# A change to a kernel

A Trainium2 kernel in raw Bass. Each change is traced through the code before it is run; then its result is given, and at the end why.

## The inputs

From the reference program:

~~~python
kernel_name = 'mk_conv_preact_d4_conv_nchw16_02b452'
~~~

The reference program's inputs, by name, type and shape:

~~~text
x: float32 [4, 16, 512, 512]
L0_conv_blk1_w1: float32 [1, 3, 5, 5]
L0_conv_blk1_b1: float32 [1]
L0_conv_blk1_w2: float32 [1, 3, 5, 5]
L0_conv_blk1_b2: float32 [1]
L0_conv_blk1_w3: float32 [1, 3, 5, 5]
L0_conv_blk1_b3: float32 [1]
L0_conv_blk1_a: float32 []
L0_conv_blk1_b: float32 []
L0_conv_blk1_c: float32 []
L0_conv_blk2_w1: float32 [1, 3, 5, 5]
L0_conv_blk2_b1: float32 [1]
L0_conv_blk2_w2: float32 [1, 3, 5, 5]
L0_conv_blk2_b2: float32 [1]
L0_conv_blk2_w3: float32 [1, 3, 5, 5]
L0_conv_blk2_b3: float32 [1]
L0_conv_blk2_a: float32 []
L0_conv_blk2_b: float32 []
L0_conv_blk2_c: float32 []
L1_conv_weight_int8: float32 [16, 16, 3, 3]
L1_conv_scale_weight: float32 [16]
L1_conv_bias: float32 [16]
L3_conv_w_real: float32 [16, 16, 3, 3]
L3_conv_w_imag: float32 [16, 16, 3, 3]
L3_conv_b_real: float32 [16]
L3_conv_b_imag: float32 [16]
~~~

## The kernel

This version passes the check below. Parts that the changes do not touch are left out, as marked.

~~~python
from contextlib import ExitStack
from dataclasses import dataclass
import numpy as np
import concourse.bass as bass
from concourse import mybir
F32 = mybir.dt.float32
F16 = mybir.dt.float16
ALU = mybir.AluOpType
ACT = mybir.ActivationFunctionType
AX = mybir.AxisListType
NB, NC, NH, NW = 4, 16, 512, 512
PAD = 8
# ... lines 13 to 16 left out
DX = [-8, -4, -2, -1, 0, 1, 2, 4, 8]
GS = 32.0
YS = 1024.0
WS = 1024.0
NPIX = 2 * NH * NW
MAGIC = 12582912.0
def split16(a):
    hi = a.astype(np.float16)
    return hi, (a - hi.astype(np.float64)).astype(np.float16)
def constants():
# ... lines 27 to 30 left out
        h8, s = ((1, 0), (0, 0), (1, 1), (0, 1))[row // 8 + 1]
        v8 = row + 8 * h8 - 16 * s
        return 8 * (2 * v8 + chan % 2) + 4 * s + 2 * h8 + chan // 2
    sel = np.zeros((27, 3, 32, 128), np.float32)
    for var, bk in enumerate((0, 8, 31)):
        for v in range(16):
            for m in range(2):
# ... lines 38 to 49 stand in the diff
    th = 2 * np.pi / NW
    for p in range(128):
        r, ch = p // 16, p % 16
        rep[ch, p] = 1
        pt[p, r] = 1
        pt[p, 8 + ch // 2] = 1
        pt[p, 16 + ch // 2] = 64 * 512.0 / NPIX
# ... lines 57 to 64 left out
    hs = 8 * np.arange(64)[None, :] + (np.arange(128) // 16)[:, None]
    chs = np.stack([np.cos(th * hs), np.sin(th * hs)], 1).astype(np.float32)
    c["chs"] = np.stack([chs, np.roll(chs, 64, 0)], 1)
    w = np.arange(NW)
    wp = np.stack([w[0::2], w[1::2]])
    c["cs"] = np.stack([np.cos(th * wp), np.sin(th * wp)]).astype(np.float32)
    n = np.arange(NW)
    kern = np.zeros(NW)
    for j in range(1, NW // 2):
        kern += 2.0 / NW * np.sin(th * j * n)
    kern[0::2] = 0
    hil = np.zeros((128, 2, 2, 260))
    for pi in range(2):
        for k in range(2):
            win = 2 * (128 * k + np.arange(128)) + pi
            wout = 2 * np.arange(256) + 1 - pi
            hil[:, pi, k, :256] = WS * kern[(wout[None, :] - win[:, None]) % NW]
            hil[:, pi, k, 256] = WS / NW * np.sin(th * win)
            hil[:, pi, k, 257] = WS * 2 / NW
            hil[:, pi, k, 258] = -WS / NW * np.cos(th * win)
            hil[:, pi, k, 259] = -WS / NW * np.sin(th * win)
    c["hil"] = np.stack(split16(hil), 1)
    phi = np.zeros((48, 64, 128))
    for o in range(16):
        for r in range(8):
            hh = 8 * np.arange(64) + r
            phi[o, :, r * 16 + o] = -16
            phi[16 + o, :, r * 16 + o] = -16 * np.cos(th * hh)
            phi[32 + o, :, r * 16 + o] = -16 * np.sin(th * hh)
    hi, lo = split16(phi)
    c["phi"] = np.concatenate([hi, hi, lo[16:48]])
    c["id16"] = np.eye(128, dtype=np.float16)
    c["id32"] = np.eye(128, dtype=np.float32)
    c["band"] = (np.abs(np.arange(144)[None, :] - 8 - np.arange(128)[:, None]) <= 8).astype(np.float16)
# ... lines 99 to 111 left out
        self.sem, self.n = sem, 0
# ... lines 113 to 116 left out
def dram(t, off, ap):
    return bass.AP(tensor=t.tensor, offset=t.offset + off, ap=ap)
def over(t, dims):
    return bass.AP(tensor=t.tensor, offset=t.offset, ap=[list(t.ap[0])] + dims)
# ... lines 121 to 134 left out
        sb = self.sb
        self.ones = sb(top, "ones", [128, 128], F32)
        self.pt = sb(top, "pt", [128, 64], F32)
        self.cscale = sb(top, "cscale", [128, 2], F32)
        self.cbias = sb(top, "cbias", [128, 2], F32)
# ... lines 140 to 153 left out
    def sb(self, ctx, name, shape, dt):
        return ctx.enter_context(self.nc.sbuf_tensor(name, shape, dt))
    def ps(self, ctx, name, shape, dt=F32):
        return ctx.enter_context(self.nc.psum_tensor(name, shape, dt))
    def sem(self, name):
        return self.top.enter_context(self.nc.semaphore(name))
# ... lines 160 to 162 left out
        self.sem = sem
# ... lines 164 to 166 left out
    def step(self, v, ins):
        self.tick(ins)
        v.wait_ge(self.sem, self.tick.n)
        return self.tick.n
# ... lines 171 to 179 left out
def root_step(s, ch_sem, at, s_root, ve, sq):
    s.wait_ge(ch_sem, at)
    s.activation(sq, ve, ACT.Sqrt).then_inc(s_root, 1)
def inverse(v, ch, s_root, n_root, tot, c2, col):
    at = ch.step(v, v.tensor_scalar(c2[:, 1:2], tot, 1e-30, None, ALU.max))
    v.wait_ge(s_root, n_root)
    ch.step(v, v.reciprocal(c2[:, 3:4], c2[:, 2:3]))
    ch.step(v, v.tensor_scalar(col[:, 0:1], c2[:, 3:4], WS, None, ALU.mult))
    ch.step(v, v.reciprocal(col[:, 1:2], col[:, 0:1]))
    return at
def spread_v(v, ch, K, mv, psum, n, s_pe, base):
# ... lines 191 to 193 left out
    ch.step(v, v.tensor_tensor(d, mv[:, :, 0], K.mean[:, 0:n], ALU.subtract))
    ch.step(v, v.tensor_tensor(d, d, d, ALU.mult))
    marks.append(ch.step(v, v.tensor_tensor(d, d, mv[:, :, 1], ALU.add)))
# ... lines 197 to 199 left out
def spread_p(p, ch_sem, marks, K, mv, psum, n, s_pe):
    p.wait_ge(ch_sem, marks[0])
    p.matmul(psum[:, 0:n], K.ones[:, :], mv[:, :, 0], start=True, stop=True).then_inc(s_pe, 1)
    p.wait_ge(ch_sem, marks[1])
    p.matmul(psum[:, 0:n], K.ones[:, :], K.f_t[0][:, 0:n], start=True, stop=True).then_inc(s_pe, 1)
def own(v, ch, K, dst, tab, tmp):
# ... lines 206 to 209 left out
    ch.step(v, v.tensor_reduce(dst, tv, AX.X, ALU.add))
def layer0(K):
    nc, a, k, top = K.nc, K.a, K.k, K.top
    sb, ps, sem = K.sb, K.ps, K.sem
    xs, ys, x, x1 = K.xs, K.ys, K.x, K.x1
    f_t, rstd, ones, pt = K.f_t, K.rstd, K.ones, K.pt
    cscale, cbias, wq, swq, gm, vm, sv, blhs = K.cscale, K.cbias, K.wq, K.swq, K.gm, K.vm, K.sv, K.blhs
    NU = NB * 16
    NG = 8 * NB
    with ExitStack() as ctx:
        xin = [sb(ctx, f"a_x{i}", [128, 2, 2048], F32) for i in range(2)]
        h = sb(ctx, "a_hl", [128, 8, 2, PW], F16)
        wc = [sb(ctx, f"wc{i}", [128, 2, 2, 3, 9, 32], F16) for i in range(2)]
# ... lines 223 to 235 left out
        tt_ = [sb(ctx, f"c_t{i}", [128, 512], F32) for i in range(3)]
        chs = sb(ctx, "w_chs", [128, 2, 2, 64], F32)
        mw = [sb(ctx, f"w_mw{i}", [128, 2, n], F32) for i, n in enumerate((48, 80))]
        mwh = [sb(ctx, f"w_mwh{i}", [128, 2, n], F16) for i, n in enumerate((48, 80))]
        wt = [sb(ctx, f"w_wt{i}", [128, 1792], F16) for i in range(2)]
        yt = [sb(ctx, f"c_y{i}", [128, 4, 2, PW], F16) for i in range(2)]
# ... lines 242 to 256 stand in the diff
        pp = ps(ctx, "c_p", [128, 4, 512])
        pq = ap[:, 16:512]
        w_ld, w_p, w_rt, w13_ld, w13_p, w13_rt, a_v = (sem(n) for n in ("w0_ld", "w0_p", "w0_rt", "w13_ld", "w13_p", "w13_rt", "a_v"))
        a_ld = [sem(f"a_ld{i}") for i in range(2)]
        a_sd, a_bn, a_p, a_rt, a_g, a_hi, a_lo, a_pad, w_sw = (sem("a_" + n) for n in ("sd", "bn", "p", "rt", "g", "hi", "lo", "pad", "sw"))
        c_ld = [sem(f"c_ld{i}") for i in range(2)]
        c_yd = [sem(f"c_yd{i}") for i in range(2)]
# ... lines 264 to 270 stand in the diff
        def place(u):
            blk, r = divmod(u, NU)
            b, q = divmod(r, 16)
            return blk, b, q // 2, q % 2
        def stage_of(u, g):
            nxt, half = (u + 1) // 2 + 2, u % 2
            return (nxt, (g + 2) % 4) if nxt < NG and g // 2 == half else (None, None)
        def rows(t, u, m, row, chan):
            blk, b, p, half = place(u)
            return dram(t, b * NC * NH * NW + (2 * p + m) * chan + 256 * half * row, [[row, 64], [64 * row, 4], [1, NW]])
        def pair(b, g, slot=0, bk=0):
            return ((b * 9 + g) * 16 * 2 + slot) * CP + bk * RW
        def n_xs(i):
            return 16 * sum(2 + (r % 8 in (0, 7)) for r in range(i))
        def n_ys(u):
            return 16 * sum(8 + 4 * (place(r)[2] in (0, 7)) for r in range(u % 2, u, 2))
        def n_win(u):
            return 32 * sum(1 + (place(r)[2] == 0) for r in range(u % 2, u + 1, 2))
        def table_of(u):
            return u - 8 if 0 <= u - 8 < 64 else None
        def xwin(u):
            return xin[u % 2][:, 0, :].rearrange("p (g w) -> p g w", w=NW)
# ... lines 293 to 298 stand in the diff
        with nc.Block() as block:
            @block.vector
            def _(v):
                def v0(i):
                    v.wait_ge(a_ld[i % 2], 128 * (i // 2 + 1))
                    for j in range(8):
                        v.bn_stats(ast[:, j, :], xin[i % 2][:, j // 4, 512 * (j % 4):512 * (j % 4) + 512]).then_inc(a_bn, 1)
                    v.wait_ge(a_bn, 8 * (i + 1))
                    mark["m", i] = ch.step(v, v.bn_aggr(am[:, 0, :], ast[:, :, :].rearrange("p a b -> p (a b)")))
                def v1(i):
                    v.wait_ge(a_p, 2 * i + 1)
                    ch.step(v, v.tensor_scalar(amm[:, 0:1], ap[:, 0:1], 1.0 / 128, None, ALU.mult))
                    ch.step(v, v.tensor_tensor(d0, am[:, :, 0], amm[:, 0:1], ALU.subtract))
                    mark["d", i] = ch.step(v, v.scalar_tensor_tensor(d0, d0, d0, am[:, :, 1], ALU.mult, ALU.add))
                def v2(i):
                    v.wait_ge(a_p, 2 * i + 2)
                    ch.step(v, v.tensor_scalar(f_t[1][:, 0:1], ap[:, 1:2], 1.0 / 128, None, ALU.mult))
                    mark["rt", i] = root(v, ch, a_rt, i + 1, ve, sq, r0, t0, f_t[1][:, 0:1], rstd[:, 0:1], EPS5)
                    ch.step(v, v.tensor_scalar(amm[:, 1:2], rstd[:, 0:1], GS, None, ALU.mult))
                    xv = xin[i % 2][:, :, :].rearrange("p c n -> p (c n)")
                    v.tensor_scalar(xv, xv, amm[:, 0:1], amm[:, 1:2], ALU.subtract, ALU.mult).then_inc(a_g, 1)
                    v.wait_ge(a_g, i + 1)
                def v3(i):
                    xr, (hi, lo) = views(i)
                    v.wait_ge(a_hi, i + 1)
# ... lines 324 to 352 stand in the diff
                    return ch.step(v, v.tensor_tensor(o, i0, i1, op))
                def ts(o, i0, s, op=ALU.mult, s2=None, op2=None):
                    if op2 is None:
                        return ch.step(v, v.tensor_scalar(o, i0, s, s2, op))
                    return ch.step(v, v.tensor_scalar(o, i0, s, s2, op, op2))
                def six(u_r, u_i, outs):
                    ts(outs[0], u_r[:, :, 1], 1.0)
                    ts(outs[1], u_i[:, :, 1], -1.0)
                    tt(outs[2], u_r[:, :, 0], u_r[:, :, 2], ALU.add)
                    tt(outs[3], u_i[:, :, 0], u_i[:, :, 2], ALU.add)
                    ts(outs[3], outs[3], -1.0)
                    tt(outs[4], u_i[:, :, 0], u_i[:, :, 2], ALU.subtract)
                    tt(outs[5], u_r[:, :, 0], u_r[:, :, 2], ALU.subtract)
                def channel_weights():
# ... lines 367 to 371 left out
                    for ro in range(8):
                        for ky in range(3):
                            ri = ro + ky - 1
                            if 0 <= ri < 8:
                                dst = qf[:, :, 16 * ro:16 * ro + 16]
                                ch.step(v, v.scalar_tensor_tensor(dst, rq[:, ky], pt[:, ri:ri + 1], dst, ALU.mult, ALU.add))
                    ch.step(v, v.tensor_copy(wq[:, 0], qf[:, :, :]))
                    ch.step(v, v.tensor_tensor(wq[:, 1], qf[:, :, :], wq[:, 0], ALU.subtract))
                    ch.step(v, v.memset(qf[:, :, :], 0.0))
                    for s_, to, ky in ((0, 0, 0), (1, 112, 2)):
                        q0, q2 = qf[:, 0, to:to + 16], qf[:, 1, to:to + 16]
                        ts(q0, rq[:, ky, 0], pt[:, 40 + s_:41 + s_])
                        ch.step(v, v.scalar_tensor_tensor(q0, rq[:, ky, 1], pt[:, 42 + s_:43 + s_], q0, ALU.mult, ALU.add))
                        ts(q2, rq[:, ky, 2], pt[:, 40 + s_:41 + s_])
                    ch.step(v, v.tensor_copy(K.whq[:, 0], qf[:, 0:2]))
                    ch.step(v, v.tensor_tensor(K.whq[:, 1], qf[:, 0:2], K.whq[:, 0], ALU.subtract))
                    ts(ur[:, 0], rr[:, 1], 1.0)
                    tt(ur[:, 1], rr[:, 0], rr[:, 2], ALU.add)
                    tt(ur[:, 2], rj[:, 0], rj[:, 2], ALU.subtract)
                    ts(ui[:, 0], rj[:, 1], 1.0)
                    tt(ui[:, 1], rj[:, 0], rj[:, 2], ALU.add)
                    tt(ui[:, 2], rr[:, 2], rr[:, 0], ALU.subtract)
# ... lines 394 to 397 left out
                    mark["g3"] = ch.step(v, v.tensor_reduce(c2b[:, 0:1], tfb[:, :], AX.X, ALU.add))
                def scaled_weights():
# ... lines 400 to 419 left out
                    tt(vm[:, 1], vf[:, :, :], vm[:, 0], ALU.subtract)
                    ts(blhs[:, :], blhs[:, :], sv[0:2, 0:1], ALU.mult, GS, ALU.mult)
                    ts(sv[:, 1:2], sv[:, 1:2], 1.0 / GS)
                    v.wait_ge(w_c, 16)
                def table(ht, z):
# ... lines 425 to 428 left out
                    v.scalar_tensor_tensor(m0, src[1], chs[:, z, 0, ht:ht + 1], src[0], ALU.mult, ALU.add).then_inc(w_f, 1)
                    v.wait_ge(w_f, w0 + 1)
                    v.scalar_tensor_tensor(m1, src[2], chs[:, z, 1, ht:ht + 1], m0, ALU.mult, ALU.add).then_inc(w_f, 1)
                    v.wait_ge(w_f, w0 + 2)
                    if ht:
                        v.wait_ge(w_t, 6 * (ht - 1) + 2 + 4 * z)
                    v.tensor_copy(mwh[z][:, 0], mw[z][:, 1]).then_inc(w_f, 1)
                    v.wait_ge(w_f, w0 + 3)
                    v.tensor_tensor(mwh[z][:, 1], mw[z][:, 1], mwh[z][:, 0], ALU.subtract).then_inc(w_f, 1)
                def halves(u, g):
                    n = 4 * u + g
                    y, tl = yt[u % 2], tt_[n % 3]
                    hi, lo = y[:, g, 0, PAD:PAD + NW], y[:, g, 1, PAD:PAD + NW]
# ... lines 442 to 444 left out
                    v.tensor_scalar(hi, tl[:, :], YS, None, ALU.mult).then_inc(c_hi, 1)
                    v.wait_ge(c_hi, n + 1)
                    v.scalar_tensor_tensor(lo, tl[:, :], YS, hi, ALU.mult, ALU.subtract).then_inc(c_lo, 1)
                def total(u, g):
                    blk, b, p, half = place(u)
# ... lines 450 to 453 left out
                    v.tensor_tensor(xw[:, g, :], tl[:, :], xw[:, g, :], ALU.add).then_inc(c_lo, 1)
# ... lines 455 to 458 left out
                def extremes(u):
                    blk, b, p, half = place(u)
                    r = u - NU
                    flat = xwin(u).rearrange("p g w -> p (g w)")
                    v.tensor_reduce(K.x1max[:, r:r + 1], flat, AX.X, ALU.max).then_inc(c_mm, 1)
                    v.tensor_reduce(K.x1min[:, r:r + 1], flat, AX.X, ALU.min).then_inc(c_mm, 1)
                    if half == 1:
                        v.wait_ge(c_bn, 4 * (r + 1))
                        v.bn_aggr(K.mv1[:, r // 2, :], st[:, :, :].rearrange("p a b -> p (a b)")).then_inc(c_ag, 1)
# ... lines 468 to 479 stand in the diff
                    for g in range(4):
                        i, s = stage_of(u, g)
                        if i is not None:
                            (v0, v1, v2, v3)[s](i)
                        if (u, g) == (2, 3):
                            channel_weights()
# ... lines 486 to 489 left out
                        if table_of(u) is not None and g % 2 == 0:
                            table(table_of(u), g // 2)
                        (total if blk else halves)(u, g)
                    if blk:
                        extremes(u)
            @block.tensor
            def _(p):
                def p0(i):
                    p.wait_ge(a_v, mark["m", i])
                    p.matmul(ap[:, 0:1], ones[:, :], am[:, :, 0], start=True, stop=True).then_inc(a_p, 1)
                def p1_(i):
                    p.wait_ge(a_v, mark["d", i])
                    p.matmul(ap[:, 1:2], ones[:, :], d0, start=True, stop=True).then_inc(a_p, 1)
                def products(u, g):
                    blk, b, pr, half = place(u)
                    n = 4 * u + g
                    pg, buf, wu = pp[:, n % 4, :], win[half], wc[pr % 2]
# ... lines 507 to 512 left out
                    for di, dx in enumerate(DX):
                        for z, (wl, xl) in enumerate(((0, 0), (0, 1), (1, 0))):
                            for j in range(4):
                                bk = 4 * g + j
                                var = 0 if (half, bk) == (0, 0) else (2 if (half, bk) == (1, 15) else 1)
                                t = p.matmul(
                                    pg[32 * j:32 * j + 32, :], wu[:, blk, wl, var, di, :],
                                    buf[:, bk, xl * PW + PAD + dx:xl * PW + PAD + dx + NW],
# ... lines 521 to 542 stand in the diff
                for u in range(2 * NU):
                    for g in range(4):
                        i, s = stage_of(u, g)
                        products(u, g)
                        if s == 0:
                            p0(i)
                        if s == 1:
                            p1_(i)
                        if (u, g) == (2, 2):
                            p.wait_ge(w13_ld, 160)
                            p.wait_ge(a_v, mark["v", 2])
                            p.matmul(pq[:, 0:432], rep[:, :], w16[:, :, :].rearrange("p j n -> p (j n)"), start=True, stop=True).then_inc(w13_p, 1)
                        if (u, g) == (3, 1):
                            p.wait_ge(a_v, mark["g3"])
                            p.wait_ge(a_v, mark["v", 3])
                            p.matmul(pq[:, 0:1], ones[:, :], c2b[:, 0:1], start=True, stop=True).then_inc(w13_p, 1)
            @block.scalar
            def _(s):
                def hi(i):
# ... lines 562 to 565 left out
                    s.activation(hi_, xr, ACT.Copy).then_inc(a_hi, 1)
                def evict(u, g):
                    blk, b, _, half = place(u)
                    n = 4 * u + g
                    s.wait_ge(c_pe, n + 1)
                    if n >= 3:
# ... lines 572 to 583 stand in the diff
                        i, st_ = stage_of(u, g)
                        if st_ == 2:
                            root_step(s, a_v, mark["rt", i], a_rt, ve, sq)
                        if (u, g) == (4, 3):
                            root_step(s, a_v, mark["sv"], w13_rt, c2b[:, 1:2], c2b[:, 2:3])
                        evict(u, g)
                        if st_ == 2:
                            hi(i)
            @block.gpsimd
            def _(q):
                def mirror(i):
                    hv = h[:, :, :, :].rearrange("p r l w -> p (r l) w")
                    q.wait_ge(a_lo, i + 1)
                    for to, fr in pads:
                        q.tensor_copy(hv[:, :, to], hv[:, :, fr]).then_inc(a_pad, 1)
                def table(ht, z):
                    wx = wt[ht % 2][:, 384 * z:384 * z + 384].rearrange("p (l f r o) -> p l f r o", l=2, f=3, o=16)
                    mt = wt[ht % 2][:, 768:1792].rearrange("p (l f r o) -> p l f r o", l=2, f=4, o=16)
                    q.wait_ge(w_f, 8 * ht + 4 * z + 4)
                    if ht >= 2 and z == 0:
                        q.wait_ge(w_td[ht % 2], 16 * (ht // 2))
                    for l in range(2):
                        row = over(pt[:, 28:32], [[0, 3], [1, 4], [0, 16]])
                        if z == 0:
                            q.tensor_tensor(wx[:, l], over(mwh[0][:, l, :], [[16, 3], [0, 4], [1, 16]]), row, ALU.mult).then_inc(w_t, 1)
                            continue
                        q.tensor_tensor(wx[:, l], over(mwh[1][:, l, :], [[32, 3], [0, 4], [1, 16]]), row, ALU.mult).then_inc(w_t, 1)
                        q.tensor_tensor(mt[:, l], over(mwh[1][:, l, 16:80], [[16, 4], [0, 8], [1, 16]]),
                                        over(pt[:, 32:40], [[0, 4], [1, 8], [0, 16]]), ALU.mult).then_inc(w_t, 1)
                mirror(0)
                mirror(1)
                for u in range(2 * NU):
                    for g in range(4):
# ... lines 617 to 619 left out
                        if table_of(u) is not None and g % 2 == 0:
                            table(table_of(u), g // 2)
                    if u < NU:
                        hv = yt[u % 2][:, :, :, :].rearrange("p r l w -> p (r l) w")
                        q.wait_ge(c_lo, 4 * u + 4)
                        for to, fr in pads:
                            q.tensor_copy(hv[:, :, to], hv[:, :, fr]).then_inc(c_pad, 1)
            @block.sync
            def _(e):
                def load_x(i):
                    b, g = divmod(i, 8)
                    if i >= 2:
                        e.wait_ge(a_lo, i - 1)
                    for c, r in ((c, r) for c in range(2) for r in range(4)):
                        e.dma_start(xin[i % 2][:, c, NW * r:NW * r + NW],
                                    dram(x, ((b * NC + 2 * g + c) * NH + 16 * r) * NW, [[NW, 16], [64 * NW, 8], [1, NW]])).then_inc(a_ld[i % 2], 16)
                def store_xs(i):
                    b, g = divmod(i, 8)
                    e.wait_ge(a_pad, 2 * (i + 1))
                    for c, gp, slot in [(0, g, 1), (1, g + 1, 0)] + [(1, 0, 0)] * (g == 0) + [(0, 8, 1)] * (g == 7):
                        e.dma_start(dram(xs, pair(b, gp, slot), [[VP, 16], [4 * RW, 8], [1, 4 * RW]]),
                                    h[:, 4 * c:4 * c + 4].rearrange("p r l w -> p (r l w)")).then_inc(a_sd, 16)
                def load(u):
                    blk, b, p, half = place(u)
# ... lines 644 to 650 stand in the diff
                        e.wait_ge(c_yd[0], n_ys(r))
                        e.wait_ge(c_yd[1], n_ys(r + 1))
                    else:
                        e.wait_ge(a_sd, n_xs(8 * b + min(7, p + 1) + 1))
                    for gp in (0, 1) if p == 0 else (p + 1,):
                        for h8 in range(2):
                            e.dma_start(win[half][gp % 2 + 2 * h8:128:4].rearrange("p k w -> p (k w)"),
                                        dram(src, pair(b, gp, 0, 16 * half) + h8 * (8 * VP - RW), [[CP, 16], [RW, 2], [1, 16 * RW]])).then_inc(c_ld[half], 16)
# ... lines 659 to 667 left out
                def store_y(u):
                    blk, b, p, half = place(u)
                    e.wait_ge(c_pad, 2 * (u + 1))
                    for j in (0, 2, 1, 3):
                        y = yt[u % 2][32 * j:32 * j + 32].rearrange("p r l w -> p r (l w)")
                        for m, gp, slot in [(0, p, 1), (1, p + 1, 0)] + [(1, 0, 0)] * (p == 0) + [(0, 8, 1)] * (p == 7):
                            e.dma_start(dram(ys, pair(b, gp, slot, 16 * half + j), [[VP, 16], [4 * RW, 4], [1, RW]]), y[m::2]).then_inc(c_yd[u % 2], 16)
                def store_x1(u):
                    e.wait_ge(c_lo, 4 * u + 4)
                    blk, b, p, half = place(u)
                    for m, z in ((m, z) for m in range(2) for z in range(2)):
# ... lines 679 to 692 stand in the diff
                e.dma_start(w16[:, 0, :].rearrange("i (o t) -> i o t", o=16), a["L1_conv_weight_int8"].rearrange("o i y x -> i o (y x)")).then_inc(w13_ld, 16)
                for j, nm in ((1, "L3_conv_w_real"), (2, "L3_conv_w_imag")):
                    e.dma_start(w16[:, j, :], a[nm].rearrange("i o y x -> i (o y x)")).then_inc(w13_ld, 16)
                for nm, j in (("L1_conv_scale_weight", 0), ("L1_conv_bias", 1)):
                    e.dma_start(swq[:, j:j + 1], dram(a[nm], 0, [[0, 8], [1, 16], [1, 1]])).then_inc(w13_ld, 16)
                e.dma_start(K.bf[:, :], dram(a["L1_conv_bias"], 0, [[0, 128], [1, 16]])).then_inc(w13_ld, 16)
                e.dma_start(chs[:, :, :, :], k["chs"]).then_inc(w_c, 16)
                e.wait_ge(a_v, mark["blhs"])
                for j, nm in enumerate(("L3_conv_b_real", "L3_conv_b_imag")):
                    e.dma_start(blhs[j:j + 1, 0:16], a[nm].rearrange("(p n) -> p n", p=1)).then_inc(w13_ld, 16)
# ... lines 703 to 711 stand in the diff
                for u in range(2 * NU):
                    blk, b, p, half = place(u)
                    nxt = (u + 1) // 2 + 2
                    for g in range(4):
                        i, s = stage_of(u, g)
                        if s == 3:
# ... lines 718 to 722 left out
                    if blk:
# ... lines 724 to 726 left out
                    if table_of(u) is not None:
                        ht = table_of(u)
                        e.wait_ge(w_t, 6 * (ht + 1))
                        e.dma_start(K.wtab[ht], wt[ht % 2][:, :]).then_inc(w_td[ht % 2], 16)
                    if half == 0 and nxt + 2 < NG:
                        load_x(nxt + 2)
# ... lines 733 to 735 left out
def layer1(K, F):
    nc, k = K.nc, K.k
    sb, ps, sem = K.sb, K.ps, K.sem
    f_t, rstd, mean, ones, pt = K.f_t, K.rstd, K.mean, K.ones, K.pt
# ... lines 740 to 743 left out
    with ExitStack() as ctx:
# ... lines 745 to 755 left out
        p1 = pp[:, 0, :]
        xin = [sb(ctx, f"d_x{i}", [128, 4, NW], F32) for i in range(NXD)]
        tq = [sb(ctx, f"d_t{i}", [128, 4, NW], F32) for i in range(NR)]
        qt = [sb(ctx, f"d_q{i}", [128, 4, NW + 2], F16) for i in range(NQ)]
        hq = [sb(ctx, f"d_h{i}", [128, 2, NW + 2], F16) for i in range(3)]
        sx = sb(ctx, "d_sx", [128, 4, NW], F32)
        sq_ = sb(ctx, "d_sq", [128, 4, NW + 2], F16)
# ... lines 763 to 771 left out
        ch = Chain(d_v)
        mark = {}
        with nc.Block() as block:
            @block.vector
            def _(v):
                def close(n):
# ... lines 778 to 780 left out
                    v.scalar_tensor_tensor(xj, pp[:, 4 * (i % 2) + j, :], sm[:, 3:4], xj, ALU.mult, ALU.add).then_inc(d_x, 1)
# ... lines 782 to 858 left out
            def _(p):
# ... lines 860 to 883 left out
                p.transpose(p1[0:64, 0:128], mx[:, :, :].rearrange("p a b -> p (a b)"), id32[:, :]).then_inc(d_p, 1)
                p.wait_ge(d_v, mark["mxd"])
                p.matmul(p1[:, 0:64], ones[0:64, :], mxd[:, :], start=True, stop=True).then_inc(d_p, 1)
# ... lines 887 to 890 left out
                for m in ("own1", "own2"):
                    p.wait_ge(d_v, mark[m])
                    p.matmul(p1[:, 0:32], ones[:, :], f_t[0][:, 0:32], start=True, stop=True).then_inc(d_p, 1)
            @block.scalar
            def _(s):
                def seam():
                    s.wait_ge(d_sl, 128)
                    s.wait_ge(d_v, mark["seam"])
                    s.activation(sx[:, :, :], sx[:, :, :], ACT.Identity, bias=qv[:, 1:2], scale=qv[:, 0:1]).then_inc(d_sn, 1)
# ... lines 900 to 902 left out
                    s.activation(sq_[:, :, 1:NW + 1], sx[:, :, :], ACT.Identity, bias=down[:, 0:1]).then_inc(d_sc, 1)
                def scale_in(i):
# ... lines 905 to 908 left out
                    s.activation(tq[i % NR][:, :, :], xin[i % NXD][:, :, :], ACT.Identity, bias=qb[:, b:b + 1], scale=qr[:, b:b + 1]).then_inc(d_n, 1)
# ... lines 910 to 934 left out
            def _(q):
# ... lines 936 to 944 left out
            def _(e):
# ... lines 946 to 956 left out
                def load_seams():
                    e.wait_ge(d_z, 1)
                    for b in range(NB):
                        for s_, row, j in ((0, 127, 1), (1, 0, 0)):
                            e.dma_start(sx[32 * b + 16 * s_:32 * b + 16 * s_ + 16, j:j + 3, :].rearrange("p a w -> p (a w)"),
                                        dram(K.x1[b], (row * NC * 4 + s_) * NW, [[4 * NW, 16], [1, 3 * NW]])).then_inc(d_sl, 16)
                def halo(i):
# ... lines 964 to 976 left out
                    for z in range(2):
                        for t in range(2):
                            for s_, src in enumerate((above, below)):
                                p0 = 64 * z + 32 * t + 16 * s_
# ... lines 981 to 986 left out
                e.dma_start(F.cs[:, :, :, :], dram(k["cs"], 0, [[0, 128], [1, 1024]])).then_inc(F.sem, 16)
# ... lines 988 to 1000 left out
def layer2(K):
    nc, k = K.nc, K.k
    sb, ps, sem = K.sb, K.ps, K.sem
# ... lines 1004 to 1007 left out
    with ExitStack() as ctx:
# ... lines 1009 to 1014 left out
        v0 = [sb(ctx, f"e_v0{i}", [128, NW], F32) for i in range(2)]
# ... lines 1016 to 1019 left out
        pv = ps(ctx, "e_pv", [128, 4, 512])
# ... lines 1021 to 1024 left out
        e_c, e_v, e_p, e_rt, e_g, e_hi, e_lo, e_pv, e_vh, e_v0, e_v0l, e_vl, e_po, e_x, e_bn, e_ag, e_pm, e_mo = (
            sem("e_" + n) for n in ("c", "v", "p", "rt", "g", "hi", "lo", "pv", "vh", "v0", "v0l", "vl", "po", "x", "bn", "ag", "pm", "mo"))
        ch = Chain(e_v)
        mark = {}
        def cols(j):
            return max(0, 128 * j - 8), min(512, 128 * j + 136)
        with nc.Block() as block:
            @block.vector
            def _(v):
                def first(i):
                    for wb in range(1, 4):
                        n = 4 * i + wb
                        v.wait_ge(e_vh, n + 1)
                        v.scalar_tensor_tensor(vl[i % 2][:, 1, wb, :], pv[:, wb, :], 1.0 / 17, vl[i % 2][:, 0, wb, :], ALU.mult, ALU.subtract).then_inc(e_vl, 1)
                def second(i):
                    xi, s = xin[i % NXE], st[i % 2]
                    for hb in range(4):
                        n = 4 * i + hb
                        v.wait_ge(e_po, n + 1)
                        v.scalar_tensor_tensor(xi[:, hb, :], po[:, n % 3, :], 1.0 / (17 * GS), xi[:, hb, :], ALU.mult, ALU.add).then_inc(e_x, 1)
# ... lines 1045 to 1053 left out
                v3, v2 = nb[:, :].rearrange("p (b c) -> p b c", c=NC), nb[:, :].rearrange("p (t c) -> p t c", c=2)
# ... lines 1055 to 1079 left out
            def _(p):
# ... lines 1081 to 1130 left out
            def _(s):
                def prepare(i):
# ... lines 1133 to 1138 left out
                    s.activation(g[:, :, :], xi[:, :, :], ACT.Identity, bias=nb[:, i:i + 1], scale=rstd[:, t_:t_ + 1]).then_inc(e_g, 1)
# ... lines 1140 to 1142 left out
                    s.activation(h[:, 0], g[:, :, :], ACT.Copy).then_inc(e_hi, 1)
                def first(i):
                    for wb in range(4):
# ... lines 1146 to 1149 left out
                        s.activation(vl[i % 2][:, 0, wb, :], pv[:, wb, :], ACT.Copy, scale=1.0 / 17).then_inc(e_vh, 1)
                        if wb == 0:
                            if i >= 2:
                                s.wait_ge(e_v0l, i - 1)
                            s.activation(v0[i % 2][:, :], pv[:, 0, :], ACT.Copy, scale=1.0 / 17).then_inc(e_v0, 1)
                def third(i):
# ... lines 1156 to 1158 left out
                    s.activation(mo[i % 2][:, :], pm[:, :], ACT.Copy).then_inc(e_mo, 1)
# ... lines 1160 to 1171 left out
            def _(q):
                def prepare(i):
                    h = hl[i % 3]
                    q.wait_ge(e_hi, i + 1)
                    q.tensor_tensor(h[:, 1], gt[i % 2][:, :, :], h[:, 0], ALU.subtract).then_inc(e_lo, 1)
                prepare(0)
                prepare(1)
                for z in range(NI):
                    q.wait_ge(e_v0, z + 1)
                    q.tensor_tensor(vl[z % 2][:, 1, 0, :], v0[z % 2][:, :], vl[z % 2][:, 0, 0, :], ALU.subtract).then_inc(e_v0l, 1)
# ... lines 1182 to 1184 left out
            def _(e):
# ... lines 1186 to 1214 left out
def layer3(K, F):
    nc, k, out = K.nc, K.k, K.out
    sb, ps, sem = K.sb, K.ps, K.sem
# ... lines 1218 to 1223 left out
    with ExitStack() as ctx:
        fm = sb(ctx, "f_m", [128, 2, 4], F32)
        fr = sb(ctx, "f_r", [128, 2, 4], F32)
# ... lines 1227 to 1253 left out
        ch = Chain(f_v)
        mark = {}
# ... lines 1256 to 1272 left out
        with nc.Block() as block:
            @block.vector
            def _(v):
                def sums(i):
                    xi = part(i, 0)
                    v.wait_ge(sl[i], 64)
                    for z in range(1, 4):
                        if z > 1:
                            v.wait_ge(f_sum, 3 * i + z - 1)
                        v.tensor_tensor(xi[0:48, :], xi[0:48, :], part(i, z)[0:48, :], ALU.add).then_inc(f_sum, 1)
                def low(i):
                    n, h = item(i)[2], place(i)[0]
                    v.wait_ge(f_hi, i + 1)
                    v.tensor_tensor(h[0:n, 1, :, 0:256], par(gt[i % 3][0:n, :]), h[0:n, 0, :, 0:256], ALU.subtract).then_inc(f_lo, 1)
                def q_low(i):
                    n, qq = item(i)[2], place(i)[1]
                    v.wait_ge(f_qh, i + 1)
                    v.scalar_tensor_tensor(qq[0:n, 1], qp[0:n, :, 0:260], 1.0 / WS, qq[0:n, 0], ALU.mult, ALU.subtract).then_inc(f_ql, 1)
# ... lines 1291 to 1305 left out
                def finish(i):
# ... lines 1307 to 1309 left out
                    if is_sum:
                        av = a0[0:n].rearrange("p a i -> p (a i)")
                        v.wait_ge(f_y0, 2 * (i + 1))
                        v.tensor_tensor(a0[0:n], a0[0:n], a1[0:n], ALU.add).then_inc(f_os, 1)
# ... lines 1314 to 1318 left out
                        v.scalar_tensor_tensor(et[:, b % 2, :], av, 1.0 / 16, es[0:48, b, :], ALU.mult, ALU.subtract).then_inc(f_os, 1)
                    else:
                        v.wait_ge(f_ax, i - NB + 1)
                        v.tensor_tensor(par(xi[:, :]), a1[:, :, :], a0[:, :, :], ALU.add).then_inc(f_o, 1)
# ... lines 1323 to 1349 left out
            def _(p):
# ... lines 1351 to 1466 left out
            def _(s):
                def normal(i):
# ... lines 1469 to 1476 left out
                    s.activation(gt[i % 3][0:n, :], source(i)[0:n, :], ACT.Identity,
                                 bias=fm[0:n, v, b:b + 1], scale=fr[0:n, v, b:b + 1]).then_inc(f_g, 1)
                def high(i):
# ... lines 1480 to 1483 left out
                    s.activation(h[0:n, 0, :, 0:256], par(gt[i % 3][0:n, :]), ACT.Copy).then_inc(f_hi, 1)
                def turn(i):
# ... lines 1486 to 1491 left out
                    if i < NB:
                        s.activation(Tv[:, :, 0:n], tv[:, :, 0:n], ACT.Copy).then_inc(f_gt, 1)
                    else:
                        s.activation(Tv.rearrange("p z (h n) -> p z h n", h=2), tv.rearrange("p z (h n) -> p z h n", h=2)[:, :, 1::-1], ACT.Copy).then_inc(f_gt, 1)
                def hilbert(i):
# ... lines 1497 to 1500 left out
                    s.activation(qq[0:n, 0], qp[0:n, :, 0:260], ACT.Copy, scale=1.0 / WS).then_inc(f_qh, 1)
                def correct(s_):
# ... lines 1503 to 1508 left out
                    s.activation(k_[0:n, :, 0:6], kv, ACT.Copy).then_inc(f_k, 1)
                    if s_:
                        s.activation(k_[0:n, :, 6:8], kv[:, :, 2:4], ACT.Identity, bias=K.swq[:, 1:2], scale=inv(NB * s_)).then_inc(f_k, 1)
                    else:
                        s.activation(k_[0:n, :, 6:8], kv[:, :, 2:4], ACT.Identity, scale=inv(0)).then_inc(f_k, 1)
                def mix(i):
# ... lines 1515 to 1518 left out
                    for z in range(2):
                        s.activation(y0[i % 3][0:n, z], P[0:n, 0, 256 * z:256 * z + 256], ACT.Identity,
                                     bias=k_[0:n, 6 + z:7 + z], scale=inv(i)).then_inc(f_y0, 1)
# ... lines 1522 to 1540 left out
            def _(q):
                def add_x(i):
                    q.wait_ge(f_y0, 2 * (i + 1))
                    q.tensor_tensor(y0[i % 3][:, :, :], y0[i % 3][:, :, :], par(xin[i % NXF][:, :]), ALU.add).then_inc(f_ax, 1)
                def add_waves(i):
# ... lines 1546 to 1548 left out
                    q.tensor_tensor(t1[i % 3][0:n], t1[i % 3][0:n], t2[i % 2][0:n], ALU.add).then_inc(f_aw, 1)
# ... lines 1550 to 1556 left out
            def _(e):
                def load(i):
                    b, ht, n, is_sum = item(i)
                    if is_sum:
                        if b >= 2:
                            e.wait_ge(f_g, b - 1)
                        for z in range(4):
                            e.dma_start(part(b, z)[0:48, :], dram(mom[b, z], 0, [[NW, 48], [1, NW]])).then_inc(sl[b], 16)
# ... lines 1565 to 1569 left out
                    e.dma_start(xin[i % NXF][:, :], dram(x3[b], 512 * (ht % 16) * NW + ht // 16 * NW, [[4 * NW, 128], [1, NW]])).then_inc(io[i % NXF], 16)
# ... lines 1571 to 1628 left out
    for group, aps, pre in ((inputs, a, "in_"), (constants(), k, "const_")):
# ... lines 1630 to 1639 left out
~~~

## The check

Each version is built for the chip and then run in the instruction-level simulator with its race detector on. The run must end, and the outputs must be finite and agree with the reference within bounds. A version can fail by a data race, a semaphore race, a deadlock, NaN or inf, wrong values, a read of memory that it has not written, or a refusal by the build. The simulator fills memory that was never written with NaN and refuses most reads of bytes that still belong to an earlier tile.

## Change 1, to the kernel above

~~~diff
--- before.py
+++ after.py
@@ -38,12 +38,18 @@
                 for kc in range(3):
                     for i, dy in enumerate(DX):
                         sel[kc * 9 + i, var, v * 2 + m, slot(refl(16 * bk + v + dy) - 16 * bk, m + kc)] += 1
-    c["sel"] = sel
-    emb = np.zeros((15, 3, 27), np.float32)
+    three = np.zeros((96, 3, 32, 128), np.float16)
+    tri = np.zeros((96, 3), np.float32)
+    for z in range(3):
+        three[32 * z:32 * z + 27] = sel
+        tri[32 * z:32 * z + 32, z] = 1
+    c["sel"] = three
+    c["tri"] = tri
+    emb = np.zeros((15, 3, 96), np.float32)
     for d in range(3):
         for kc in range(3):
             for ky in range(5):
-                emb[kc * 5 + ky, d, kc * 9 + DX.index((1 << d) * (ky - 2))] = 1
+                emb[kc * 5 + ky, d, kc * 9 + DX.index((1 << d) * (ky - 2)) + 32 * np.arange(3)] = 1
     c["emb"] = emb
     rep = np.zeros((16, 128), np.float32)
     pt = np.zeros((128, 64), np.float32)
@@ -242,15 +248,17 @@
         st = sb(ctx, "c_st", [128, 8, 6], F32)
         win = [sb(ctx, "c_w0", [128, 16, RW], F16)]
         with ExitStack() as inner:
-            sel = sb(inner, "sel", [27, 3, 32, 128], F32)
-            emb = sb(inner, "emb", [15, 3, 27], F32)
+            sel = sb(inner, "sel", [96, 3, 32, 128], F16)
+            emb = sb(inner, "emb", [15, 3, 96], F32)
+            tri = sb(inner, "tri", [96, 3], F32)
             wd = sb(inner, "wd", [15, 2, 3, 5], F32)
             we = sb(inner, "we", [15, 2, 3, 9], F32)
             pv = sb(inner, "pv", [128, 2, 8], F32)
-            cc = sb(inner, "cc", [27, 2, 9], F32)
-            c2 = sb(inner, "c2", [128, 16], F32)
+            cc = sb(inner, "cc", [96, 2, 9], F32)
+            cp = sb(inner, "cp", [96, 3, 2, 9], F16)
+            cch = sb(inner, "cch", [96, 18], F16)
+            c2 = sb(inner, "c2", [128, 32], F32)
             s0 = sb(inner, "s0", [128, 2, 2], F32)
-            tf = sb(inner, "tf", [128, 3, 9, 32], F32)
             p1 = ps(inner, "p1", [128, 512])
             p3 = ps(inner, "p3", [128, 3, 2, 512])
         win.append(sb(ctx, "c_w1", [128, 16, RW], F16))
@@ -264,7 +272,7 @@
         c_xd = [sem(f"c_xd{i}") for i in range(2)]
         c_1d = [sem(f"c_1d{i}") for i in range(2)]
         c_pe, c_act, c_hi, c_lo, c_pad, c_bn, c_mm, c_ag = (sem("c_" + n) for n in ("pe", "act", "hi", "lo", "pad", "bn", "mm", "ag"))
-        w_c, w_f, w_t = (sem("w_" + n) for n in ("c", "f", "t"))
+        w_c, w_f, w_t, w_sel, w_hi = (sem("w_" + n) for n in ("c", "f", "t", "sel", "hi"))
         w_td = [sem(f"w_td{i}") for i in range(2)]
         ch = Chain(a_v)
         mark = {}
@@ -293,6 +301,10 @@
         def views(i):
             xr = xin[i % 2][:, :, :].rearrange("p c (r w) -> p c r w", w=NW)
             return xr, [h[:, :, l, PAD:PAD + NW].rearrange("p (c r) w -> p c r w", c=2) for l in range(2)]
+        def wide(blk, z, var):
+            if z is None:
+                return p3[:, var, :, 0:288].rearrange("p h (c b d) -> p b d h c", b=2, d=9)[:, blk]
+            return wc[0][:, blk, z, var].rearrange("p d (h c) -> p d h c", h=2)
         pads = [(slice(0, PAD), slice(2 * PAD, PAD, -1)), (slice(PAD + NW, PW), slice(PW - PAD - 2, PW - 2 * PAD - 2, -1))]
         d0 = f_t[0][:, 0:1]
         ve, sq, r0, t0 = (z[:, 0:1] for z in f_t[2:6])
@@ -324,29 +336,42 @@
                     v.tensor_tensor(lo, xr, hi, ALU.subtract).then_inc(a_lo, 1)
                 def taps():
                     v.wait_ge(w_ld, 320)
+                    for d, runs in enumerate([[(2, 0, 5)], [(1, 0, 2), (4, 2, 1), (6, 3, 2)], [(0, 0, 2), (4, 2, 1), (7, 3, 2)]]):
+                        for to, fr, n in runs:
+                            mark["we"] = ch.step(v, v.tensor_tensor(
+                                we[:, :, d, to:to + n], wd[:, :, d, fr:fr + n], over(pv[0:15, :, d:d + 1], [[8, 2], [0, n]]), ALU.mult))
+                def square():
+                    v.wait_ge(w_p, 1)
+                    ch.step(v, v.tensor_copy(cc[:, :, :].rearrange("p b d -> p (b d)"), p1[0:96, 0:18]))
+                    sq_ = c2[0:27, 8:26].rearrange("p (b d) -> p b d", b=2)
+                    ch.step(v, v.tensor_tensor(sq_, cc[0:27], cc[0:27], ALU.mult))
+                    mark["sum"] = ch.step(v, v.tensor_reduce(c2[0:27, 0:2], sq_, AX.X, ALU.add))
+                def pieces():
+                    v.wait_ge(w_p, 2)
+                    mark["w"] = ch.step(v, v.tensor_scalar(c2[:, 2:4], p1[:, 32:34], 1e-30, None, ALU.max))
+                    v.wait_ge(w_rt, 1)
+                    ch.step(v, v.reciprocal(c2[:, 6:8], c2[:, 4:6]))
+                    ch.step(v, v.tensor_scalar(s0[:, 0, :], c2[:, 6:8], WS, None, ALU.mult))
+                    ch.step(v, v.tensor_tensor(cc[:, :, :], cc[:, :, :], over(s0[0:96, 0, :], [[1, 2], [0, 9]]), ALU.mult))
+                    for z in range(3):
+                        ch.step(v, v.tensor_copy(cp[:, z], cc[:, :, :]))
+                        if z < 2:
+                            ch.step(v, v.tensor_tensor(cc[:, :, :], cc[:, :, :], cp[:, z], ALU.subtract))
+                    c18 = cch[:, :].rearrange("p (b d) -> p b d", b=2)
+                    ch.step(v, v.tensor_scalar(c18, cp[:, 0], tri[:, 0:1], None, ALU.mult))
+                    for z in (1, 2):
+                        mark["cch"] = ch.step(v, v.scalar_tensor_tensor(c18, cp[:, z], tri[:, z:z + 1], c18, ALU.mult, ALU.add))
+                def norms():
+                    ch.step(v, v.reciprocal(s0[:, 1, :], s0[:, 0, :]))
+                    for blk, scale in enumerate((GS, YS)):
+                        ch.step(v, v.tensor_scalar(cscale[:, blk:blk + 1], s0[:, 1, blk:blk + 1], 1.0 / scale, None, ALU.mult))
+                    c6 = c2[:, 8:14].rearrange("p (b d) -> p b d", b=2)
+                    ch.step(v, v.tensor_tensor(c6, pv[:, :, 0:3], pv[:, :, 3:6], ALU.mult))
+                    ch.step(v, v.tensor_reduce(cbias[:, :], c6, AX.X, ALU.add))
                     for blk in range(2):
-                        for d, runs in enumerate([[(2, 0, 5)], [(1, 0, 2), (4, 2, 1), (6, 3, 2)], [(0, 0, 2), (4, 2, 1), (7, 3, 2)]]):
-                            for to, fr, n in runs:
-                                mark["we"] = ch.step(v, v.tensor_scalar(
-                                    we[:, blk, d, to:to + n], wd[:, blk, d, fr:fr + n], pv[0:15, blk, d:d + 1], None, ALU.mult))
-                    v.wait_ge(w_p, 1)
-                    mark["cc"] = ch.step(v, v.tensor_copy(cc[:, :, :].rearrange("p b d -> p (b d)"), p1[0:27, 0:18]))
-                def norms():
-                    for blk in range(2):
-                        ch.step(v, v.tensor_tensor(c2[0:27, 4:13], cc[:, blk, :], cc[:, blk, :], ALU.mult))
-                        mark["sum"] = ch.step(v, v.tensor_reduce(c2[0:27, 13 + blk:14 + blk], c2[0:27, 4:13], AX.X, ALU.add))
-                    v.wait_ge(w_p, 3)
-                    for blk in range(2):
-                        mark["w", blk] = inverse(v, ch, w_rt, blk + 1, p1[:, 32 + blk:33 + blk], c2, s0[:, blk, :])
-                        ch.step(v, v.tensor_scalar(cscale[:, blk:blk + 1], s0[:, blk, 1:2], 1.0 / (GS if blk == 0 else YS), None, ALU.mult))
-                        ch.step(v, v.tensor_tensor(c2[:, 4:7], pv[:, blk, 0:3], pv[:, blk, 3:6], ALU.mult))
-                        ch.step(v, v.tensor_reduce(cbias[:, blk:blk + 1], c2[:, 4:7], AX.X, ALU.add))
+                        v.wait_ge(w_hi, 3 * blk + 3)
                         for var in range(3):
-                            ch.step(v, v.tensor_scalar(
-                                tf[:, var].rearrange("p d (h c) -> p d h c", h=2),
-                                p3[:, var, :, 0:288].rearrange("p h (c b d) -> p b d h c", b=2, d=9)[:, blk], s0[:, blk, 0:1], None, ALU.mult))
-                        ch.step(v, v.tensor_copy(wc[0][:, blk, 0], tf[:, :, :, :]))
-                        mark["wc"] = ch.step(v, v.tensor_tensor(wc[0][:, blk, 1], tf[:, :, :, :], wc[0][:, blk, 0], ALU.subtract))
+                            mark["wc"] = ch.step(v, v.tensor_tensor(*(wide(blk, z, var) for z in (1, None, 0)), ALU.subtract))
                 rr = rp[:, 1, :].rearrange("p (o y x) -> p y o x", y=3, x=3)
                 rj = rp[:, 2, :].rearrange("p (o y x) -> p y o x", y=3, x=3)
                 def tt(o, i0, i1, op):
@@ -468,12 +493,16 @@
                 ch.step(v, v.memset(ones[:, :], 1.0))
                 ch.step(v, v.memset(we[:, :, :, :], 0.0))
                 mark["blhs"] = ch.step(v, v.memset(blhs[:, :], 0.0))
-                v0(0), v1(0)
+                v0(0)
                 taps()
-                v2(0), v3(0)
-                v0(1), v1(1), v2(1)
+                v1(0)
+                square()
+                v2(0)
+                v0(1), v1(1)
+                pieces()
+                v3(0)
+                v2(1), v3(1)
                 norms()
-                v3(1)
                 v0(2), v1(2)
                 for u in range(2 * NU):
                     blk, b, p, half = place(u)
@@ -521,22 +550,23 @@
                                     start=(di == 0 and z == 0), stop=(di == 8 and z == 2), tile_position=(0, 32 * j))
                     t.then_inc(c_pe, 1)
                 p0(0)
-                p1_(0)
                 p.wait_ge(w_ld, 320)
                 p.wait_ge(a_v, mark["we"])
                 for d in range(3):
-                    t = p.matmul(p1[0:27, 0:18], emb[:, d, :], we[:, :, d, :], start=d == 0, stop=d == 2)
+                    t = p.matmul(p1[0:96, 0:18], emb[:, d, :], we[:, :, d, :], start=d == 0, stop=d == 2)
                 t.then_inc(w_p, 1)
-                p.wait_ge(a_v, mark["cc"])
+                p1_(0)
+                p.wait_ge(a_v, mark["sum"])
+                p.matmul(p1[:, 32:34], ones[0:27, :], c2[0:27, 0:2], start=True, stop=True).then_inc(w_p, 1)
+                p0(1)
+                p1_(1)
+                p.wait_ge(w_sel, 16)
+                p.wait_ge(a_v, mark["cch"])
                 for var in range(3):
                     for col in range(32):
                         t = p.matmul(p3[:, var, col // 16, 18 * (col % 16):18 * (col % 16) + 18], sel[:, var, col, :],
-                                     cc[:, :, :].rearrange("p b d -> p (b d)"), start=True, stop=True)
+                                     cch[:, :], start=True, stop=True)
                 t.then_inc(w_p, 1)
-                p0(1)
-                p1_(1)
-                p.wait_ge(a_v, mark["sum"])
-                p.matmul(p1[:, 32:34], ones[0:27, :], c2[0:27, 13:15], start=True, stop=True).then_inc(w_p, 1)
                 p0(2)
                 p1_(2)
                 p.wait_ge(a_v, mark["wc"])
@@ -572,12 +602,24 @@
                         s.wait_ge(c_lo, n - 2)
                     s.activation(tt_[n % 3][:, :], pp[:, n % 4, :], ACT.Tanh,
                                  bias=cbias[:, blk:blk + 1], scale=cscale[:, blk:blk + 1]).then_inc(c_act, 1)
+                for blk in range(2):
+                    pre = f"L0_conv_blk{blk + 1}_"
+                    for d, nm in enumerate("abc"):
+                        s.dma_start(wd[:, blk, d, :], a[f"{pre}w{d + 1}"].rearrange("a k y x -> (a k y) x")).then_inc(w_ld, 16)
+                        s.dma_start(pv[:, blk, d:d + 1], dram(a[pre + nm], 0, [[0, 128], [1, 1]])).then_inc(w_ld, 16)
+                        s.dma_start(pv[:, blk, 3 + d:4 + d], dram(a[f"{pre}b{d + 1}"], 0, [[0, 128], [1, 1]])).then_inc(w_ld, 16)
+                s.dma_start(emb[:, :, :], k["emb"]).then_inc(w_ld, 16)
+                s.dma_start(tri[:, :], k["tri"]).then_inc(w_ld, 16)
+                s.dma_start(sel[:, :, :, :], k["sel"]).then_inc(w_sel, 16)
                 root_step(s, a_v, mark["rt", 0], a_rt, ve, sq)
                 hi(0)
+                root_step(s, a_v, mark["w"], w_rt, c2[:, 2:4], c2[:, 4:6])
                 root_step(s, a_v, mark["rt", 1], a_rt, ve, sq)
                 hi(1)
+                s.wait_ge(w_p, 3)
                 for blk in range(2):
-                    root_step(s, a_v, mark["w", blk], w_rt, c2[:, 1:2], c2[:, 2:3])
+                    for var in range(3):
+                        s.activation(wide(blk, 0, var), wide(blk, None, var), ACT.Copy).then_inc(w_hi, 1)
                 s.wait_ge(a_v, mark["wc"])
                 for u in range(2 * NU):
                     for g in range(4):
@@ -644,7 +686,7 @@
                     src = ys if blk else xs
                     if u >= 2:
                         e.wait_ge(c_pe, 4 * (u - 1))
-                    else:
+                    elif u == 1:
                         e.wait_ge(a_v, mark["wc"])
                     if blk:
                         r = 16 * b + 2 * min(7, p + 1) + 2
@@ -679,14 +721,6 @@
                         e.dma_start(dram(x1[b], (2 * p + m) * 4 * NW + (2 * half + z) * NW, [[4 * NC * NW, 64], [64 * 4 * NC * NW, 2], [1, NW]]),
                                     xwin(u)[m::2, 2 * z:2 * z + 2]).then_inc(c_1d[u % 2], 16)
                 load_x(0)
-                for blk in range(2):
-                    pre = f"L0_conv_blk{blk + 1}_"
-                    for d, nm in enumerate("abc"):
-                        e.dma_start(wd[:, blk, d, :], a[f"{pre}w{d + 1}"].rearrange("a k y x -> (a k y) x")).then_inc(w_ld, 16)
-                        e.dma_start(pv[:, blk, d:d + 1], dram(a[pre + nm], 0, [[0, 128], [1, 1]])).then_inc(w_ld, 16)
-                        e.dma_start(pv[:, blk, 3 + d:4 + d], dram(a[f"{pre}b{d + 1}"], 0, [[0, 128], [1, 1]])).then_inc(w_ld, 16)
-                e.dma_start(emb[:, :, :], k["emb"]).then_inc(w_ld, 16)
-                e.dma_start(sel[:, :, :, :], k["sel"]).then_inc(w_ld, 16)
                 load_x(1)
                 e.dma_start(rep[:, :], k["rep"]).then_inc(w13_ld, 16)
                 e.dma_start(pt[:, :], k["pt"]).then_inc(w13_ld, 16)
@@ -703,9 +737,9 @@
                 store_xs(0)
                 load_x(2)
                 store_xs(1)
-                load_x(3)
                 load(0)
                 load(1)
+                load_x(3)
                 for q in range(2):
                     e.dma_start(wc[1][q:128:2].rearrange("p a b v d c -> p (a b v d c)"),
                                 wc[0][1 - q:128:2].rearrange("p a b v d c -> p (a b v d c)")).then_inc(w_sw, 16)
~~~

### Trace

1. Hunks in order.
 - `constants`: `sel` becomes fp16 `three` [96,3,32,128]; new `tri` [96,3]; `emb` gets 96 columns.
 - Allocation in `inner`: `sel` fp16, `emb` [15,3,96], `cc` [96,2,9], new `tri`, `cp`, `cch`; `c2` has 32 columns; `tf` goes.
 - Semaphores: `w_sel`, `w_hi` added.
 - `wide` is a view of `p3` or `wc[0]`.
 - Vector: `taps` merged over blocks; `square`, `pieces`, new `norms`.
 - Vector prologue reordered.
 - PE prologue reordered; the `sel` products now use `cch`.
 - Scalar: takes over the constant DMAs, one root for both blocks, six Copies out of `p3`.
 - `load`: only u == 1 waits for `wc`.
 - Sync: constant loads removed; `load_x(3)` moved behind `load(1)`.

2. Constants. `three[32 * z:32 * z + 27] = sel` fits [27,3,32,128]. The entries are small counts, exact in fp16. `emb` repeats column kc*9+dy at +0, +32, +64, so `cc` holds three copies; rows 27..31 of each group come out as zero. `tri` selects group z. All 96 rows are written.

3. Space. `inner` now holds 24576 (`sel`) + 1152 + 12 + 120 + 216 + 64 + 72 + 108 + 36 + 128 + 16, about 26.5 KB. The old `sel` alone was 49152. The peak does not grow. PSUM is unchanged.

4. Does `w_ld` still reach 320? The scalar loop gives 2*3*3 = 18 DMAs, then `emb` and `tri`: 20*16 = 320. `sel` has its own `w_sel`, waited at 16 by PE before the products. Waiting for full counts is what the Trainium skill's DMA page requires. These DMAs sit on the ACT queue before any scalar wait, and ACT may issue plain DMAs.

5. `taps`. `over(pv[0:15, :, d:d+1], [[8, 2], [0, n]])` steps 8 per block, the row width of `pv`. Output and `wd` slices are [15,2,n]. Targets for d=1 are 1,2,4,6,7 and for d=2 are 0,1,4,7,8, as before. `we` was zeroed by a waited step.

6. `square` and the sum. PE writes `p1[0:96, 0:18]` and raises `w_p` to 1; Vector waits for 1, copies 18 columns, squares 27 rows into `c2[0:27, 8:26]`, and reduces to `c2[0:27, 0:2]`. PE waits for `mark["sum"]`, then writes `p1[:, 32:34]`, `w_p` = 2. Vector's read of that bank ended before the mark, so PE and Vector do not meet there.

7. `pieces`. `root_step(..., c2[:, 2:4], c2[:, 4:6])` takes the square root of 2:4 into 4:6; `w_rt` = 1, waited at 1. Columns 6:8 get reciprocals, `s0[:, 0, :]` gets WS/norm per block. The factor view `[[1, 2], [0, 9]]` matches. `cc` is at most about 1024 in size, inside fp16. Three roundings and two subtractions give `cp[:, 0..2]`; `c18` keeps piece z on group z, and the other terms are zero, so the selection is exact. The K=96 product sums the three pieces in fp32, which preserves accuracy close to fp32.

8. Shapes of `wide`. The `p3` view is [128,9,2,16], the `wc[0]` view is [128,9,(2 16)] split alike. Three free dims match what other `tensor_tensor` calls here use. `(1, None, 0)` gives lo = p3 − hi, with one PSUM input. The column order (c b d) agrees with `cch` as (b d).

9. Do `norms` constants survive? `s0[:, 1, :]` is norm/WS; `cscale` divides by GS and YS; `c6` is [128,2,3] and reduces to `cbias` [128,2]. These equal the former values.

10. Deadlock run.
 - Vector: v0(0), taps, v1(0), square, v2(0), v0(1), v1(1), pieces, v3(0), v2(1), v3(1), norms.
 - PE: p0(0) (`a_p` 1), emb products (`w_p` 1), p1_(0) (`a_p` 2), sum (`w_p` 2), p0(1) (3), p1_(1) (4), sel products (`w_p` 3).
 - Scalar: rt 0, hi(0), w, rt 1, hi(1), `w_p` 3, Copies.

 v1(0) needs `a_p` 1, ready before PE waits for `we`. v2(0) needs 2; v1(1) needs 3; pieces needs `w_p` 2, issued before p0(1). The scalar root for `w` comes after hi(0), whose `a_g` comes from v2(0). v3(0) needs `a_hi` 1, already given. norms needs `w_hi` 3 and 6 after hi(1). Scalar's waits hidden inside `hi` are not printed. No printed cycle appears.

11. Shared small buffers under the new order. v1(1) rewrites `amm[:, 0:1]`, but v2(0) ended with `v.wait_ge(a_g, i + 1)`. It rewrites `d0` after p1_(0) was seen through `a_p` 2. v0(1) reads `xin[1]`, while v3(0) still uses `xin[0]`. `load_x(2)` still waits `a_lo` 1.

12. Removed wait in `load(0)`. It guarded memory shared with `inner`. `win = [sb(ctx, "c_w0"...)]` precedes `inner`, so `win[0]` does not alias it; only `win[1]` does. Its load(1) still waits for `wc`. Are all readers of `inner` done then? PE's reads of `sel` and `cch` lead to `w_p` 3, scalar, `w_hi` 6, Vector, `wc`. DMAs were awaited. The `wc[0]` swap DMAs follow load(1) on sync, so the wait protects them too. Data for load(0) comes with `a_sd` at n_xs(2) = 16*(3+2) = 80.

13. `load_x(3)` behind load(1): load(1) needs `wc`, which needs x tiles 0 and 1 only. v0(2) uses load_x(2), issued earlier.

14. `pp` overlays `p1`/`p3`. PE waits for `wc` before products, and the last read of `p3` is that very step.

15. PSUM bank sharing in the new reads. After `w_hi` = 3 Scalar goes on to Copy block 1, var 0, from `p3[:, 0, :, ...]`; Vector, released by `v.wait_ge(w_hi, 3 * blk + 3)` for block 0, reads `p3[:, 0]` too. Nothing orders these reads, and they share bank and quadrants. The Trainium skill's PSUM page says ScalarE and VectorE reads of one bank at once raise a collision on silicon. As a memory race there is no writer: both sides read `p3`, and the `wc[0]` slices written and read differ in block. Whether the simulator's detector reports two reads is not settled by the code. For block 1 Vector waits for 6, when Scalar has finished.

16. Weighing. Arithmetic, counts, aliasing and wait order close. The riskiest new access is `load(0)` without `wc`, closed by the allocation of `c_w0` before `inner`; the remaining doubt is the read-against-read overlap on `p3` banks, which would be a bank conflict if reported. As a race it has no writer, so the forecast is a pass with that reservation.

Verdict before the run: it passes the check (chance of passing: 73 in 100).

### Result

The version failed with a data race.

~~~text
PsumBankConflict: PSUM bank conflict (core 0): DVE READ(p3) and the earlier Activation READ(p3) both use PSUM bank 2, partitions 0-31, and nothing orders them: the earlier instruction is Activation instruction #30 and engine DVE is only synchronized with Activation instructions through #29.
Prior Instruction I-61287 : ACT Activation out=[dt.float16@wc0_set+1728:[[3456, 128], [1, 288]]] in=[dt.float32@p3_set+9:[[3072, 128], [1, 9], [512, 2], [18, 16]], 0, 1, 0] func=ActivationFunctionType.Copy  update:S[w_hi]++1
Current Instruction I-199 : DVE TensorTensor wait:S[w_hi]>=3 out=[dt.float16@wc0_set+864:[[3456, 128], [1, 288]]] in=[dt.float32@p3_set:[[3072, 128], [1, 9], [512, 2], [18, 16]], dt.float16@wc0_set:[[3456, 128], [1, 288]]] op=AluOpType.subtract  update:S[a_v]++1
~~~

## Trying a fix

Step 15 found this: `v.wait_ge(w_hi, 3 * blk + 3)` syncs DVE through Activation #29, while #30, block 1's first Copy, reads p3 bank 2, which DVE's block 0 subtract reads too. DVE must wait for all six Copies before its first p3 read.

~~~diff
--- before.py
+++ after.py
@@ -369,6 +369,6 @@
                     ch.step(v, v.tensor_tensor(c6, pv[:, :, 0:3], pv[:, :, 3:6], ALU.mult))
                     ch.step(v, v.tensor_reduce(cbias[:, :], c6, AX.X, ALU.add))
+                    v.wait_ge(w_hi, 6)
                     for blk in range(2):
-                        v.wait_ge(w_hi, 3 * blk + 3)
                         for var in range(3):
                             mark["wc"] = ch.step(v, v.tensor_tensor(*(wide(blk, z, var) for z in (1, None, 0)), ALU.subtract))
~~~

Scalar's two-by-three loop raises `w_hi` exactly six times, and none of those Copies needs anything from the subtracts, so the wait ends and every Activation read of p3 precedes every DVE read. No space or count changes. The remaining risk is a second fault behind this one: the left-out waits in `hi`, or `load(0)` running without `wc`. The printed order supports both, so a pass is likely. Chance of passing: 87 in 100.

The patched version passed the check.

The run confirms that one wait for six passes; it was not run on a chip. The patch cures the fault but adds more order than the banks need. "DVE must wait for all six Copies before its first p3 read" is too strong: waits of 4, 5 and 6 for vars 0, 1 and 2 would do. What goes is block 0's overlap with block 1's Copies. "The printed order supports both" overreaches: waits in `hi` are left out.

## Why change 1 failed

The Trainium skill's PSUM page gives the rule: two engines must not access one bank and quadrant at once, reads against reads included. The check reported this pair because nothing orders it. Before the change only VectorE read `p3`, after `v.wait_ge(w_p, 3)`, so no second reader existed. On a chip, overlapping reads would raise `PSUM_COLLISION` and mostly return wrong data; how often they would overlap was not run.

The trace in hindsight. Step 15 found the exact pair and then dropped it: "As a memory race there is no writer". It called the detector's treatment unsettled, and step 16 forecast a pass "with that reservation". The PSUM page, cited in that same step, counts reads against reads as a collision, and the run reported the unordered bank conflict as a failure. The pair deserved the verdict, not a reservation.

Step 16 also ranked `load(0)` as the riskiest new access, although step 12 had closed that one by allocation order. Its sentence that "wait order" closes is false, since step 15 had just found two reads that no wait orders. Step 14's statement about the last `p3` read covers only the later overlay by `pp`, not the two readers.

The trace named no second fault, and the patched version showed none.

To carry over. When a change gives a PSUM tile a second reading engine, check that waits order every pair of accesses that two engines make to one bank and quadrant, reads included. Data interleaved within a bank is not separated by a per-block semaphore count.
